# A change to a kernel

A Trainium2 kernel in Tile for eight cores. Each change is traced through the code before it is run; then its result is given, and at the end why.

## The inputs

From the reference program:

~~~python
kernel_name = 'mk_prb_d1_jaxref_r8_1b6516'
~~~

The reference program's inputs, by name, type and shape, before any split over the cores:

~~~text
L0_attn_hidden_states: bfloat16 [8, 256, 256]
L0_attn_W_in: bfloat16 [256, 8512]
L0_attn_conv_w: bfloat16 [4352, 4]
L0_attn_conv_b: bfloat16 [4352]
L0_attn_A: bfloat16 [64]
L0_attn_D: bfloat16 [64]
L0_attn_dt_bias: bfloat16 [64]
L0_attn_norm_w: bfloat16 [4096]
L0_attn_W_out: bfloat16 [4096, 256]
L0_ffn_W1: bfloat16 [6, 1024, 256]
L0_ffn_B1: bfloat16 [6, 1024]
L0_ffn_W2: bfloat16 [6, 256, 1024]
L0_ffn_B2: bfloat16 [6, 256]
L0_ffn_LN_G: bfloat16 [5, 256]
L0_ffn_LN_B: bfloat16 [5, 256]
~~~

## The kernel

This version passes the check below.

~~~python
import numpy as np
import ml_dtypes
import concourse.bass as bass
import concourse.tile as tile
from concourse import mybir
from concourse.replica_groups import PhysicalAddress, get_dma_mask_from_physical, logical_to_physical_core_id
BF = mybir.dt.bfloat16
F32 = mybir.dt.float32
AF = mybir.ActivationFunctionType
OP = mybir.AluOpType
GROUPS = [list(range(8))]
EPS = 1e-5
def input_shard_spec():
    c8 = ("core_a", "core_b", "hbm")
    return {
        "L0_attn_hidden_states": (c8, None, None),
        "L0_ffn_W1": (None, c8, None),
        "L0_ffn_W2": (None, None, c8),
    }
def _consts():
    p = np.arange(128)
    ident = np.eye(128, dtype=np.float32)
    mask = (p[:, None] <= p[None, :]).astype(np.float32)
    neg = np.where(p[:, None] < p[None, :], -1e30, 0.0).astype(np.float32)
    sel = np.zeros((128, 8), np.float32)
    for i in range(128):
        if i % 32 < 24:
            sel[i, i % 8] = -1.0
    return np.concatenate([ident, mask, sel, neg], axis=1).astype(ml_dtypes.bfloat16)
LAT = 0.12
def _patterns():
    hi = (np.arange(512) % 128 >= 64).astype(np.float32)
    c = np.ones((128, 512), np.float32)
    c[27::32] = -1e30 * hi
    lo = np.broadcast_to((np.arange(256) % 128 < 64).astype(np.float32), (64, 256))
    return c.astype(ml_dtypes.bfloat16), np.ascontiguousarray(lo).astype(ml_dtypes.bfloat16)
class Job:
    __slots__ = ("eng", "cost", "fn", "deps", "alloc", "free", "prio", "aset", "batch", "lat", "end", "start", "n")
    def __init__(self, eng, cost, fn, deps, alloc, free, prio, aset, batch, lat):
        self.eng, self.cost, self.fn, self.deps = eng, cost, fn, [d for d in deps if d is not None]
        self.alloc, self.free, self.prio, self.aset, self.batch, self.lat = alloc, free, prio, aset, batch, lat
        self.end = self.start = None
class Plan:
    def __init__(self, slots):
        self.jobs = []
        self.slots = {k: [0.0] * n for k, n in slots.items()}
        self.left = {}
    def job(self, eng, cost, fn, deps=(), alloc=(), free=(), prio=50, aset=None, batch=None, lat=LAT):
        j = Job(eng, cost, fn, deps, alloc, free, prio, aset, batch, lat)
        j.n = len(self.jobs)
        self.jobs.append(j)
        if batch is not None:
            self.left[batch] = self.left.get(batch, 0) + 1
        return j
    def run(self):
        t_eng = {}
        cur_set, lock, mode = None, None, None
        todo, outs, wait, rdy = [], {}, {}, {}
        for j in self.jobs:
            ds = set(j.deps)
            wait[j] = len(ds)
            for d in ds:
                outs.setdefault(d, []).append(j)
            if not ds:
                todo.append(j)
                rdy[j] = 0.0
        order = []
        while todo:
            best = {}
            for j in todo:
                est = max(t_eng.get(j.eng, 0.0), rdy[j])
                ok = True
                for p in j.alloc:
                    if not self.slots[p]:
                        ok = False
                        break
                    est = max(est, min(self.slots[p]))
                if not ok:
                    continue
                key = est
                if j.eng == "P" and j.aset != mode:
                    key = est + 0.1
                if j.eng == "A":
                    if lock is not None and j.batch != lock and j.aset is not None:
                        continue
                    if j.aset is not None and j.aset != cur_set and j.batch is None:
                        key = est + 1.5
                b = best.get(j.eng)
                now = t_eng.get(j.eng, 0.0)
                k = (max(key, now + 0.15), j.prio, j.n)
                if b is None or k < b[0]:
                    best[j.eng] = (k, est, j)
            assert best, [(j.n, j.eng) for j in todo][:20]
            k, est, j = min(best.values(), key=lambda v: (v[1], v[0]))
            cost = j.cost
            if j.eng == "A" and j.aset is not None and j.aset != cur_set:
                cost += 1.29
                cur_set = j.aset
            if j.eng == "P" and j.aset != mode:
                cost += 0.11
                mode = j.aset
            if j.batch is not None:
                self.left[j.batch] -= 1
                lock = j.batch if self.left[j.batch] else None
            for p in j.alloc:
                self.slots[p].remove(min(self.slots[p]))
            j.start = est
            j.end = est + cost
            t_eng[j.eng] = j.end
            for p in j.free:
                self.slots[p].append(j.end + j.lat)
            todo.remove(j)
            order.append(j)
            for o in outs.get(j, ()):
                wait[o] -= 1
                if not wait[o]:
                    rdy[o] = max([0.0] + [d.end + (d.lat if d.eng != o.eng else 0.02) for d in o.deps])
                    todo.append(o)
        self.finish = max(j.end for j in order)
        for j in order:
            if j.fn is not None:
                j.fn()
        return order
def bc(ap, shape):
    return ap.to_broadcast(shape)
def kernel(tc: tile.TileContext, ins: dict, outs: list) -> None:
    nc = tc.nc
    V, S, G, T = nc.vector, nc.scalar, nc.gpsimd, nc.tensor
    x_in = ins["L0_attn_hidden_states"]
    Wi = ins["L0_attn_W_in"]
    out = outs[0]
    csg_d, ilo_d = (nc.inline_tensor(a, name=n) for a, n in zip(_patterns(), ("csg_d", "ilo_d")))
    cst_d = nc.inline_tensor(_consts(), name="cst_d")
    from contextlib import ExitStack
    es = ExitStack()
    with es:
        P = es.enter_context(tc.tile_pool(name="persist", bufs=1))
        WP = es.enter_context(tc.tile_pool(name="wp", bufs=5))
        R2 = es.enter_context(tc.tile_pool(name="rot", bufs=2))
        H1 = es.enter_context(tc.tile_pool(name="hp", bufs=1))
        DG = es.enter_context(tc.tile_pool(name="dgp", bufs=8))
        R3 = es.enter_context(tc.tile_pool(name="rot3", bufs=3))
        DR = es.enter_context(tc.tile_pool(name="dr", bufs=1, space=bass.MemoryType.DRAM))
        BIG = es.enter_context(tc.tile_pool(name="big", bufs=2, space=bass.MemoryType.PSUM))
        MED = es.enter_context(tc.tile_pool(name="med", bufs=2, space=bass.MemoryType.PSUM))
        FF = es.enter_context(tc.tile_pool(name="ff", bufs=2, space=bass.MemoryType.PSUM))
        SSDP = lambda n: 60 + 2 * n
        plan = Plan({"WP": 5, "BIG": 2, "MED": 2, "FF": 2, "u": 3, "E": 3, "g1": 3, "dg": 8, "M": 2, "h": 1})
        J = plan.job
        pe = lambda cols: cols * 0.52e-3
        def pt(shape, dt, name):
            return P.tile(shape, dt, name=name)
        x0 = pt([128, 2, 256], BF, "x0")
        cst = pt([128, 392], BF, "cst")
        ident = cst[:, 0:128]
        mask = cst[:, 128:256]
        sel = cst[:, 256:264]
        neg = cst[:, 264:392]
        st1 = pt([124, 128], BF, "st1")
        st2 = pt([34, 512], BF, "st2")
        st3 = pt([10, 128], BF, "st3")
        Ah = pt([64, 1], BF, "Ah")
        dtb = pt([64, 1], BF, "dtb")
        Dbc = pt([128, 64], BF, "Dbc")
        b2 = pt([6, 256], BF, "b2")
        w1s = pt([128, 6, 256], BF, "w1s")
        w2s = pt([128, 6, 2, 128], BF, "w2s")
        w16 = pt([128, 2, 320], BF, "w16")
        wo = pt([128, 32, 256], BF, "wo")
        ones = pt([128, 1], BF, "ones")
        zt = pt([128, 512], BF, "zt")
        neghalf = pt([128, 1], F32, "neghalf")
        identf = pt([64, 64], F32, "identf")
        xn = pt([128, 2, 256], BF, "xn")
        xnT = pt([128, 2, 256], BF, "xnT")
        pc = pt([128, 134], F32, "pc")
        cw = pt([128, 34, 4], BF, "cw")
        Dc = pt([128, 32], F32, "Dc")
        mine = [pt([128, 2, 4, 128], BF, f"mine{i}") for i in range(3)]
        wff = [pt([128, 8, 2, 4, 128], BF, f"wff{i}") for i in range(3)]
        dtT = pt([64, 256], F32, "dtT")
        Af = pt([64, 1], F32, "Af")
        cs = pt([64, 256], F32, "cs")
        spl = pt([64, 3, 256], BF, "spl")
        csg = pt([128, 2, 256], BF, "csg")
        mov = pt([128, 2, 8, 256], BF, "mov")
        dtt = pt([128, 2, 64], F32, "dtt")
        xT = pt([128, 34, 256], BF, "xT")
        dtx = pt([128, 2, 4096], BF, "dtx")
        cbm = pt([128, 3, 128], BF, "cbm")
        sz = pt([128, 32, 256], BF, "sz")
        fin0 = pt([128, 2, 256], F32, "fin0")
        fin = pt([128, 2, 256], BF, "fin")
        csd = DR.tile([8, 4, 8, 256], BF, name="csd")
        yg = sz
        sq = xT
        b1c = pc[:, 0:48]
        cbc = pc[:, 48:82]
        nwc = pc[:, 82:114]
        gc = pc[:, 114:124]
        lbc = pc[:, 124:134]
        SP = nc.sync
        DL = 1.6
        gate = [None]
        def dma(**kw):
            ins_ = SP.dma_start(**kw)
            if gate[0] is not None:
                tc.add_manual_dep(ins_.ins, gate[0].name, mybir.DependencyInfo(
                    mybir.DependencyClass.Sync, mybir.DependencyReason.DATA), reason="send first")
                gate[0] = None
        def load(kb, fn, deps=(), alloc=(), prio=50, eng="SP", n=1):
            return J(eng, max(kb / 330.0, 0.75 * n), fn, deps, alloc, (), prio, lat=DL)
        j_x = load(128, lambda: dma(out=x0[:], in_=x_in[0].rearrange("(a p) d -> p a d", p=128)), prio=0)
        j_cst = load(100, lambda: dma(out=cst[:], in_=cst_d[:, :]), prio=1)
        small = []
        def ld_small():
            q = nc.scalar
            q.dma_start(st2[:], ins["L0_attn_conv_w"][:, :].rearrange("(r p) k -> r (p k)", p=128))
            q.dma_start(st1[48:82, :], ins["L0_attn_conv_b"][:].rearrange("(r p) -> r p", p=128))
            q.dma_start(st1[0:48, :], ins["L0_ffn_B1"][:, :].rearrange("i (r p) -> (i r) p", p=128))
            q.dma_start(st1[82:114, :], ins["L0_attn_norm_w"][:].rearrange("(r p) -> r p", p=128))
            q.dma_start(st1[114:124, :], ins["L0_ffn_LN_G"][:, :].rearrange("i (r p) -> (i r) p", p=128))
            q.dma_start(st3[:], ins["L0_ffn_LN_B"][:, :].rearrange("i (r p) -> (i r) p", p=128))
            q.dma_start(dtb[:], ins["L0_attn_dt_bias"][:].rearrange("(p o) -> p o", o=1))
            q.dma_start(Ah[:], ins["L0_attn_A"][:].rearrange("(p o) -> p o", o=1))
        j_sm = J("A", 0.6, ld_small, prio=0, lat=6.2)
        def ld_w12(j):
            dma(out=w2s[:, 2 * j:2 * j + 2].rearrange("p i a h -> p (i a) h"),
                in_=ins["L0_ffn_W2"][2 * j:2 * j + 2].rearrange("i (a p) h -> p (i a) h", p=128))
            dma(out=w1s[:, 2 * j:2 * j + 2], in_=ins["L0_ffn_W1"][2 * j:2 * j + 2].rearrange("i h d -> h i d"))
        Wv = Wi[:, :].rearrange("(a p) c -> p a c", p=128)
        wc = {}
        def ld_w(c):
            if c == 16:
                t = w16
                n = 320
            else:
                t = WP.tile([128, 2, 512], BF, tag="w", name="w")
                n = 512
            dma(out=t[:], in_=Wv[:, :, c * 512:c * 512 + n])
            wc[c] = t
        j_w = {}
        j_w12 = {}
        chunks = []
        ORD = [0, 2, 1, 3, 4, 6, 5, 7]
        for g in ORD:
            chunks += [8 + g, g]
        def ldw(c, prio):
            j_w[c] = load(264 if c < 16 else 165, lambda: ld_w(c), alloc=["WP"] if c < 16 else [], prio=prio)
        ldw(16, 3)
        j_w12[0] = load(264, lambda: ld_w12(0), prio=2, n=2)
        for k in range(4):
            ldw(chunks[k], 4 + k)
        j_b2 = load(6, lambda: dma(out=b2[:], in_=ins["L0_ffn_B2"][:, :]), prio=9)
        j_w12[1] = load(264, lambda: ld_w12(1), prio=9, n=2)
        for k in range(4, 8):
            ldw(chunks[k], 6 + k)
        j_w12[2] = load(264, lambda: ld_w12(2), prio=15, n=2)
        for k in range(8, 16):
            ldw(chunks[k], 12 + k)
        j_D = load(32, lambda: dma(out=Dbc[:], in_=ins["L0_attn_D"][:].partition_broadcast(128)), prio=17)
        j_wo = []
        for k in range(4):
            def f(k=k):
                dma(out=wo[:, 8 * k:8 * k + 8, :], in_=
                             ins["L0_attn_W_out"][1024 * k:1024 * (k + 1), :].rearrange("(r p) d -> p r d", p=128))
            j_wo.append(load(524, f, prio=40 + k))
        def consts():
            V.memset(ones[:], 1.0)
            V.memset(neghalf[:], -0.5)
            V.memset(zt[:], 0.0)
        j_c0 = J("V", 0.25, consts, prio=0)
        def f_warm():
            wt = BIG.tile([128, 2, 512], F32, tag="big", name="warm")
            for k in range(10):
                T.matmul(wt[:, k % 2, :], zt[:, 0:128], zt[:], start=True, stop=True)
        J("P", 4.3, f_warm, [j_c0], ["BIG"], ["BIG"], prio=0)
        def f_csg():
            dma(out=csg[:], in_=csg_d[:, :].rearrange("p (r t) -> p r t", r=2))
            dma(out=csd[:, 3, :, :], in_=ilo_d[:, :].rearrange("(g e) t -> g e t", g=8))
        j_csg = J("SP", 1.6, f_csg, prio=16)
        j_c1 = J("V", 0.1, lambda: V.tensor_copy(identf[:], cst[0:64, 0:64]), [j_cst], prio=5)
        def ve_of(var_ap, tag, scale):
            ve = R3.tile([128, 1], F32, tag="ve" + tag, name="ve")
            V.tensor_scalar(ve[:], var_ap, scale, EPS, OP.mult, OP.add)
            return ve
        def pow_of(ve, tag):
            rs = R3.tile([128, 1], F32, tag="rs" + tag, name="rs")
            G.tensor_tensor(rs[:], ve[:], neghalf[:], OP.pow)
            return rs
        def layernorm_jobs(src, dst, deps, prio, free=(), src_fn=None):
            box = {}
            def f1():
                s = src()
                st = R3.tile([128, 6], F32, tag="bst", name="bst")
                V.bn_stats(st[:], s)
                ag = R3.tile([128, 2], F32, tag="bag", name="bag")
                V.bn_aggr(ag[:], st[:])
                box["ag"] = ag
                box["ve"] = ve_of(ag[:, 1:2], "l", 1.0)
            def f2():
                box["rs"] = pow_of(box["ve"], "l")
            def f3():
                V.tensor_scalar(dst(), src(), box["ag"][:, 0:1], box["rs"][:], OP.subtract, OP.mult)
            a = J("V", 0.73, f1, deps, prio=prio)
            b = J("G", 0.51, f2, [a], prio=prio)
            return J("V", 0.45, f3, [b], free=free, prio=prio)
        j_xnT = []
        for a in range(2):
            ln = layernorm_jobs(lambda a=a: x0[:, a, :], lambda a=a: xn[:, a, :], [j_x, j_c0], 1)
            box = {}
            def ft(a=a, box=box):
                tp = FF.tile([128, 2, 128], BF, tag="ff", name="tp")
                for d in range(2):
                    T.transpose(tp[:, d, :], xn[:, a, 128 * d:128 * d + 128], ident)
                box["tp"] = tp
            jt = J("P", 0.2, ft, [ln, j_cst], ["FF"], prio=1)
            j_xnT.append(J("V", 0.25, lambda a=a, box=box: V.tensor_copy(xnT[:, :, 128 * a:128 * a + 128], box["tp"][:]),
                           [jt], free=["FF"], prio=1))
        def vecs():
            vp = MED.tile([128, 512], BF, tag="med", name="vp")
            T.transpose(vp[:, 0:124], st1[:, :], ident[0:124, 0:124])
            T.transpose(vp[:, 124:134], st3[:, :], ident[0:10, 0:10])
            st2v = st2[:].rearrange("r (p k) -> r k p", k=4)
            for k in range(4):
                T.transpose(vp[:, 134 + 34 * k:168 + 34 * k], st2v[:, k, :], ident[0:34, 0:34])
            B["vp"] = vp
        B = {}
        j_vp = J("P", 0.4, vecs, [j_sm, j_cst], ["MED"], prio=2)
        def vecs2():
            vp = B["vp"]
            V.tensor_copy(cw[:].rearrange("p r k -> p k r"), vp[:, 134:270].rearrange("p (k r) -> p k r", k=4))
            V.tensor_copy(pc[:], vp[:, 0:134])
        j_pc = J("V", 0.45, vecs2, [j_vp], free=["MED"], prio=2)
        def dcs():
            Dv = Dbc[:].rearrange("p (c two) -> p two c", two=2)
            V.tensor_copy(Dc[0:64, :], Dv[0:64, 0, :])
            V.tensor_copy(Dc[64:128, :], Dv[64:128, 1, :])
        j_dc = J("V", 0.3, dcs, [j_sm, j_D], prio=60)
        cc = es.enter_context(tc.collective(replica_groups=GROUPS, shared_outs=[w[:] for w in wff], sems=3)) if False else None
        j_ff = []
        bcs = {}
        for j in range(3):
            last = None
            cps = []
            for l in range(2):
                box = {}
                def f1(j=j, l=l, box=box):
                    i = 2 * j + l
                    wp = MED.tile([128, 4, 128], BF, tag="med", name="wp")
                    for d in range(2):
                        T.transpose(wp[:, d, :], w1s[:, i, 128 * d:128 * d + 128], ident)
                        T.transpose(wp[:, 2 + d, :], w2s[:, i, d, :], ident)
                    box["wp"] = wp
                def f2(j=j, l=l, box=box):
                    V.tensor_copy(mine[j][:, l], box["wp"][:])
                jt = J("P", 0.28, f1, [j_w12[j], j_cst], ["MED"], prio=3)
                cps.append(J("V", 0.35, f2, [jt], free=["MED"], prio=3))
            def ft(j=j):
                if j == 0:
                    B["cc_cm"] = tc.collective(replica_groups=GROUPS, shared_outs=[w[:] for w in wff], sems=3)
                    B["cc"] = B["cc_cm"].__enter__()
                c = B["cc"]
                inc = c.remote_dma_broadcast_einops(
                    wff[j][:].rearrange("p r l k h -> p r (l k h)"),
                    mine[j][:].rearrange("p l k h -> p (l k h)"),
                    remote_sem=c.sems[j], repeat="R p f -> S p R f")
                gate[0] = c.last_trigger.ins if hasattr(c.last_trigger, "ins") else c.last_trigger
                c.wait_inc(c.sems[j], inc, acquire=[wff[j][:]])
                if j == 2:
                    B["cc_cm"].__exit__(None, None, None)
            cuts = (3, 8, 12)
            jt = J("G", 0.2, ft, cps + [j_w[chunks[cuts[j] - 1]]], prio=0)
            j_ff.append(J("SP", 6.2, None, [jt], prio=0, lat=1.2))
            for c in chunks[cuts[j]:]:
                j_w[c].deps.append(j_ff[j])
            if j < 2:
                j_w12[j + 1].deps.append(j_ff[j])
            if j == 0:
                for jj in [j_b2, j_D] + j_wo:
                    jj.deps.append(j_ff[0])
        def f_dt():
            dps = MED.tile([64, 256], F32, tag="med", name="dps")
            for a in range(2):
                T.matmul(dps[:], w16[:, a, 256:320], xnT[:, a, :], start=a == 0, stop=a == 1)
            B["dps"] = dps
        j_dt = J("P", pe(512), f_dt, j_xnT + [j_w[16]], ["MED"], prio=4)
        j_sp = J("A", 0.36, lambda: S.activation(dtT[:], B["dps"][:], AF.Softplus, bias=dtb[:]), [j_dt, j_sm],
                 free=["MED"], prio=1, aset="P")
        def f_cs():
            dA = R3.tile([64, 256], F32, tag="g1", name="dA")
            V.tensor_copy(Af[:], Ah[:])
            V.tensor_scalar(dA[:], dtT[:], Af[:], None, OP.mult)
            V.tensor_tensor_scan(cs[:], bc(ones[0:64, 0:1], [64, 256]), dA[:], 0.0, OP.mult, OP.add)
            r1 = R3.tile([64, 256], F32, tag="g1", name="r1")
            r2 = R3.tile([64, 256], F32, tag="g1", name="r2")
            V.tensor_copy(spl[:, 0, :], cs[:])
            V.tensor_tensor(r1[:], cs[:], spl[:, 0, :], OP.subtract)
            V.tensor_copy(spl[:, 1, :], r1[:])
            V.tensor_tensor(r2[:], r1[:], spl[:, 1, :], OP.subtract)
            V.tensor_copy(spl[:, 2, :], r2[:])
        j_cs = J("V", 2.9, f_cs, [j_sp, j_sm], prio=20)
        def f_csd():
            cv = csd[:].rearrange("(q r) s e t -> q r s e t", r=2)
            for s in range(3):
                dma(out=csd[:, s, :, :], in_=spl[:, s, :])
            for q in range(4):
                dma(out=mov[32 * q + 24:32 * q + 28, :, :, :].rearrange("p r e t -> p r (e t)"),
                    in_=cv[q].rearrange("r s e t -> s r (e t)"))
                dma(out=csg[32 * q:32 * q + 24, :, :], in_=cv[q, :, 0:3].rearrange("r s e t -> (s e) r t"))
        def f_mov(r):
            G.tensor_copy(mov[:, r], bc(sel.unsqueeze(2), [128, 8, 256]))
        j_mv = [J("G", 1.9, lambda r=r: f_mov(r), [j_cst, j_ff[0]] + j_xnT, prio=45) for r in range(2)]
        j_csd = J("SP", 8.2, f_csd, [j_cs, j_csg] + j_mv, prio=30, lat=2.0)
        def f_dtp():
            dtp = MED.tile([128, 2, 64], F32, tag="med", name="dtp")
            for c in range(2):
                T.transpose(dtp[:, c, :], dtT[:, 128 * c:128 * c + 128], identf[:])
            B["dtp"] = dtp
        j_dtp = J("P", 0.5, f_dtp, [j_sp, j_c1], ["MED"], prio=5)
        j_dtt = J("V", 0.25, lambda: V.tensor_copy(dtt[:], B["dtp"][:]), [j_dtp], free=["MED"], prio=5)
        cur = [xnT]
        cur_j = j_xnT
        j_fin0 = []
        FP = 10
        for i in range(6):
            box = {}
            w = wff[i // 2]
            l = i % 2
            gel = []
            for hp in range(4):
                def f1(i=i, hp=hp, box=box, w=w, l=l):
                    if hp == 0:
                        box["cur"] = cur[0]
                        box["h"] = H1.tile([128, 8, 256], BF, tag="h", name="h")
                    ph = FF.tile([128, 2, 256], F32, tag="ff", name="ph")
                    for e in range(2):
                        for d in range(2):
                            T.matmul(ph[:, e, :], w[:, 2 * hp + e, l, d, :], box["cur"][:, d, :], start=d == 0, stop=d == 1)
                    box[hp] = ph
                def f2(i=i, hp=hp, box=box):
                    for e in range(2):
                        rr = 2 * hp + e
                        S.activation(box["h"][:, rr, :], box[hp][:, e, :], AF.Gelu, bias=b1c[:, 8 * i + rr:8 * i + rr + 1])
                jm = J("P", pe(1024), f1, list(cur_j) + [j_ff[i // 2]], ["FF"] + (["h"] if hp == 0 else []), prio=FP)
                gel.append(J("A", 0.72, f2, [jm, j_pc], free=["FF"], prio=FP, aset="G", batch=i))
            nj = []
            for a in range(2):
                bx = {}
                def f3(i=i, a=a, box=box, bx=bx, w=w, l=l):
                    ts = slice(128 * a, 128 * a + 128)
                    if a == 0:
                        cur[0] = R2.tile([128, 2, 256], BF, tag="cur", name="cur") if i < 5 else None
                    box["nxt"] = cur[0]
                    po = FF.tile([128, 256], F32, tag="ff", name="po")
                    T.matmul(po[:], bc(ident[0:6, i:i + 1], [6, 128]), b2[:], start=True, stop=False)
                    for d in range(2):
                        T.matmul(po[:, 128 * d:128 * d + 128], box["cur"][:, d, ts], ident, start=False, stop=False,
                                 skip_group_check=True)
                    for rr in range(8):
                        T.matmul(po[:], box["h"][:, rr, ts], w[:, rr, l, 2:4, :].rearrange("p a b -> p (a b)"),
                                 start=False, stop=rr == 7)
                    bx["po"] = po
                jm = J("P", 1.5, f3, gel + [j_b2], ["FF"], ["h"] if a == 1 else (), prio=FP)
                if i < 5:
                    def fd(bx=bx):
                        if "xh" not in bx:
                            bx["xh"] = R2.tile([128, 256], BF, tag="xh", name="xh")
                        return bx["xh"][:]
                    ln = layernorm_jobs(lambda bx=bx: bx["po"][:], fd, [jm], FP, free=["FF"])
                    def f4(bx=bx):
                        tp = FF.tile([128, 2, 128], BF, tag="ff", name="tp")
                        for d in range(2):
                            T.transpose(tp[:, d, :], bx["xh"][:, 128 * d:128 * d + 128], ident)
                        bx["tp"] = tp
                    def f5(i=i, a=a, bx=bx, box=box):
                        ts = slice(128 * a, 128 * a + 128)
                        for d in range(2):
                            V.tensor_scalar(box["nxt"][:, d, ts], bx["tp"][:, d, :], gc[:, 2 * i + d:2 * i + d + 1],
                                            lbc[:, 2 * i + d:2 * i + d + 1], OP.mult, OP.add)
                    jt = J("P", pe(256), f4, [ln], ["FF"], prio=FP)
                    nj.append(J("V", 0.62, f5, [jt], free=["FF"], prio=FP))
                else:
                    def f6(a=a, bx=bx):
                        V.tensor_tensor(fin0[:, a, :], bx["po"][:], x0[:, a, :], OP.add)
                    j_fin0.append(J("V", 0.35, f6, [jm], free=["FF"], prio=FP))
            cur_j = nj
        def wcol(col, a, n=128):
            c = col // 512
            return wc[c][:, a, col - 512 * c:col - 512 * c + n]
        def conv_group(cts, prio):
            n = len(cts)
            box = {}
            c = 8 + cts[0] // 4
            def f1():
                up = BIG.tile([128, 4, 256], F32, tag="big", name="up")
                for e, ct in enumerate(cts):
                    for a in range(2):
                        T.matmul(up[:, e, :], wcol(4096 + 128 * ct, a), xnT[:, a, :], start=a == 0, stop=a == 1)
                box["up"] = up
            def f2():
                u = R3.tile([128, 4, 260], BF, tag="u", name="u")
                V.memset(u[:, :, 0:4], 0.0)
                V.tensor_copy(u[:, 0:n, 4:260], box["up"][:, 0:n, :])
                box["u"] = u
            j1 = J("P", pe(512 * n), f1, j_xnT + [j_w[c]], ["BIG"], ["WP"] if c < 16 else (), prio=prio)
            j2 = J("V", 0.1 + 0.27 * n, f2, [j1], ["u"], ["BIG"], prio=prio)
            js, jms = [], []
            for e, ct in enumerate(cts):
                def f3(e=e, ct=ct):
                    dg = DG.tile([128, 4, 128], BF, tag="dg", name="dg")
                    G.tensor_tensor(dg[:], bc(ident.unsqueeze(1), [128, 4, 128]),
                                    bc(cw[:, ct, :].unsqueeze(2), [128, 4, 128]), OP.mult)
                    box["dg", e] = dg
                def f4(e=e, ct=ct):
                    if e == 0:
                        box["cp"] = BIG.tile([128, 4, 256], F32, tag="big", name="cp")
                    for k in range(4):
                        T.matmul(box["cp"][:, e, :], box["dg", e][:, k, :], box["u"][:, e, k + 1:k + 257],
                                 start=k == 0, stop=k == 3)
                def f5(e=e, ct=ct):
                    S.activation(xT[:, ct, :], box["cp"][:, e, :], AF.Silu, bias=cbc[:, ct:ct + 1])
                jd = J("G", 1.0, f3, [j_pc], ["dg"], prio=prio)
                last = e == n - 1
                jm = J("P", pe(1024), f4, [jd, j2] + jms[-1:], ["BIG"] if e == 0 else (), ["dg"] + (["u"] if last else []), prio=prio - 1)
                jms.append(jm)
                js.append(J("A", 0.36, f5, [jm], free=["BIG"] if last else (), prio=prio, aset="S"))
            if cts[0] >= 32:
                return js
            def f6():
                tp = MED.tile([128, 2, 512], BF, tag="med", name="xtp")
                for c_ in range(2):
                    for e, ct in enumerate(cts):
                        T.transpose(tp[:, c_, 128 * e:128 * e + 128], xT[:, ct, 128 * c_:128 * c_ + 128], ident)
                box["tp"] = tp
            def f7():
                c0 = cts[0]
                V.tensor_tensor(
                    dtx[:, :, 128 * c0:128 * c0 + 512].rearrange("p c (h q) -> p c h q", q=64),
                    box["tp"][:].rearrange("p c (h q) -> p c h q", q=64),
                    bc(dtt[:, :, 2 * c0:2 * c0 + 8].unsqueeze(3), [128, 2, 8, 64]), OP.mult)
            jt = J("P", pe(1024), f6, js, ["MED"], prio=prio - 1)
            return J("V", 1.15, f7, [jt, j_dtt], free=["MED"], prio=prio)
        def z_group(zg, prio):
            box = {}
            def f1():
                zp = BIG.tile([128, 4, 256], F32, tag="big", name="zp")
                for e in range(4):
                    for a in range(2):
                        T.matmul(zp[:, e, :], wcol(512 * zg + 128 * e, a), xnT[:, a, :], start=a == 0, stop=a == 1)
                box["zp"] = zp
            def f2():
                S.activation(sz[:, 4 * zg:4 * zg + 4, :], box["zp"][:], AF.Silu)
            j1 = J("P", pe(2048), f1, j_xnT + [j_w[zg]], ["BIG"], ["WP"], prio=prio)
            return J("A", 0.91, f2, [j1], free=["BIG"], prio=prio, aset="S")
        j_bc = conv_group([32, 33], 21)
        def f_cb():
            cbp = MED.tile([128, 3, 128], F32, tag="med", name="cbp")
            BT = xT[:, 32, :]
            CT = xT[:, 33, :]
            for b, (jc, ic) in enumerate([(0, 0), (1, 1), (0, 1)]):
                T.matmul(cbp[:, b, :], BT[:, 128 * jc:128 * jc + 128], CT[:, 128 * ic:128 * ic + 128], start=True, stop=True)
            B["cbp"] = cbp
        def f_cb2():
            cbp = B["cbp"]
            V.tensor_tensor(cbm[:, 0:2, :], cbp[:, 0:2, :], bc(mask.unsqueeze(1), [128, 2, 128]), OP.mult)
            V.tensor_copy(cbm[:, 2, :], cbp[:, 2, :])
        j_cb = J("P", pe(384), f_cb, j_bc, ["MED"], prio=30)
        j_cbm = J("V", 0.55, f_cb2, [j_cb], free=["MED"], prio=30)
        j_cv, j_z = {}, {}
        for k, g in enumerate(ORD):
            j_cv[g] = conv_group([4 * g + e for e in range(4)], 22 + 4 * k)
            j_z[g] = z_group(g, 23 + 4 * k)
        j_nw = []
        for k8 in range(4):
            def f(k8=k8):
                for k in range(8 * k8, 8 * k8 + 8):
                    V.tensor_scalar(wo[:, k, :], wo[:, k, :], nwc[:, k:k + 1], None, OP.mult)
            j_nw.append(J("V", 1.57, f, [j_wo[k8], j_pc], prio=70))
        j_o = []
        acc = {}
        def ssd_unit(r, qp, half, prio):
            Ms = {}
            mj = []
            qs = (2 * qp, 2 * qp + 1)
            for b, (jc, ic) in enumerate([(0, 0), (1, 1), (0, 1)]):
                box = {}
                def f1(b=b, jc=jc, ic=ic, box=box):
                    lp = BIG.tile([128, 2, 512], F32, tag="big", name="lp")
                    K = 28 if b < 2 else 27
                    for qi in range(2):
                        q = 2 * qp + qi
                        T.matmul(lp[:, qi, :], csg[32 * q:32 * q + K, r, 128 * jc:128 * jc + 128],
                                 mov[32 * q:32 * q + K, r, 4 * half:4 * half + 4, 128 * ic:128 * ic + 128],
                                 start=True, stop=b == 2)
                    if b < 2:
                        for qi in range(2):
                            ps = slice(64 * qi, 64 * qi + 64)
                            lv = lp[:, qi, :].rearrange("p (e i) -> p e i", e=4)
                            for jh in range(2):
                                T.matmul(lv[64 * jh:64 * jh + 64, :, 64 * jh:64 * jh + 64], neg[ps, 64 * qi:64 * qi + 64],
                                         bc(ident[ps, 64 * qi:64 * qi + 64].unsqueeze(1), [64, 4, 64]),
                                         start=False, stop=True)
                    box["lp"] = lp
                def f2(b=b, box=box):
                    E = R3.tile([128, 8, 128], BF, tag="E", name="E")
                    S.activation(E[:], box["lp"][:].rearrange("p q (e i) -> p (q e) i", e=4), AF.Exp)
                    box["E"] = E
                def f3(b=b, box=box):
                    M = R2.tile([128, 8, 128], BF, tag=f"M{b}", name="M")
                    V.tensor_tensor(M[:], box["E"][:], bc(cbm[:, b, :].unsqueeze(1), [128, 8, 128]), OP.mult)
                    Ms[b] = M
                j1 = J("P", (0.25 if b < 2 else 0) + 0.27, f1, [j_csd], ["BIG"], prio=prio - 1, aset="L")
                j2 = J("A", 0.91, f2, [j1], ["E"], ["BIG"], prio=prio, aset="E")
                mj.append(J("V", 0.6, f3, [j2, j_cbm], ["M"] if b == 0 else (), ["E"], prio=prio))
            for qi in range(2):
                c0 = 8 * qs[qi] + 4 * r + 2 * half
                box = {}
                def f4(qi=qi, c0=c0, box=box):
                    yp = MED.tile([128, 2, 256], F32, tag="med", name="yp")
                    for ci in range(2):
                        for (b, jc, ic, st, sp) in ((0, 0, 0, True, True), (2, 0, 1, True, False), (1, 1, 1, False, True)):
                            for hh in range(2):
                                hd = 2 * (c0 + ci) + hh
                                T.matmul(yp[64 * hh:64 * hh + 64, ci, 128 * ic:128 * ic + 128],
                                         dtx[:, jc, 64 * hd:64 * hd + 64],
                                         Ms[b][:, 4 * qi + 2 * ci + hh, :], start=st, stop=sp)
                    box["yp"] = yp
                def f5(c0=c0, box=box):
                    g1 = R3.tile([128, 2, 256], BF, tag="g1", name="g1")
                    for ci in range(2):
                        V.scalar_tensor_tensor(g1[:, ci, :], xT[:, c0 + ci, :], Dc[:, c0 + ci:c0 + ci + 1],
                                               box["yp"][:, ci, :], OP.mult, OP.add)
                    V.tensor_tensor(yg[:, c0:c0 + 2, :], g1[:], sz[:, c0:c0 + 2, :], OP.mult)
                def f6(c0=c0):
                    G.tensor_tensor(sq[:, c0:c0 + 2, :], yg[:, c0:c0 + 2, :], yg[:, c0:c0 + 2, :], OP.mult)
                def f7(c0=c0):
                    first = "op0" not in acc
                    if first:
                        for a in range(2):
                            t = FF.tile([128, 512], F32, tag="ff", name=f"op{a}")
                            acc[f"op{a}"] = t
                            T.matmul(t[:, 0:257], zt[:, 0:128], zt[:, 0:257], start=True, stop=False)
                    for k in (c0, c0 + 1):
                        for a in range(2):
                            ts = slice(128 * a, 128 * a + 128)
                            T.matmul(acc[f"op{a}"][:, 0:256], yg[:, k, ts], wo[:, k, :], start=False, stop=False,
                                     skip_group_check=True)
                def f8(c0=c0):
                    for k in (c0, c0 + 1):
                        for a in range(2):
                            T.matmul(acc[f"op{a}"][:, 256:257], sq[:, k, 128 * a:128 * a + 128], ones[:],
                                     start=False, stop=False, skip_group_check=True)
                g0 = c0 // 4
                j4 = J("P", pe(768), f4, mj + [j_cv[g0]], ["MED"], ["M"] if qi == 1 else (), prio=prio - 1, aset="Y")
                j5 = J("V", 1.25, f5, [j4, j_z[g0], j_dc], free=["MED"], prio=prio)
                j6 = J("G", 1.11, f6, [j5], prio=prio)
                j7 = J("P", pe(1024), f7, [j5, j_nw[c0 // 8]] + j_fin0 + j_o[:1], ["FF", "FF"] if not j_o else (), prio=prio + 20)
                j_o.append(j7)
                j_sq.append(J("P", 0.12, f8, [j6, j_o[0]], prio=prio + 21))
        j_sq = []
        n = 0
        for qp in range(2):
            for r in range(2):
                for half in range(2):
                    ssd_unit(r, qp, half, SSDP(n))
                    n += 1
        rs_ = {}
        def f_ss():
            for a in range(2):
                T.matmul(acc[f"op{a}"][:, 0:257], zt[:, 0:128], zt[:, 0:257], start=False, stop=True)
        j_ss = J("P", 0.3, f_ss, j_sq + j_o, prio=90)
        j_f = []
        for a in range(2):
            def f1(a=a):
                rs_["ve", a] = ve_of(acc[f"op{a}"][:, 256:257], "o", 1.0 / 4096)
            def f2(a=a):
                rs_[a] = pow_of(rs_["ve", a], "o")
            def f3(a=a):
                V.scalar_tensor_tensor(fin[:, a, :], acc[f"op{a}"][:, 0:256], rs_[a][:], fin0[:, a, :], OP.mult, OP.add)
            j1 = J("V", 0.07, f1, [j_ss])
            j2 = J("G", 0.5, f2, [j1])
            j_f.append(J("V", 0.4, f3, [j2] + j_o + j_fin0))
        every = wff[0][:].rearrange("p r l k h -> p (r l k h)")[:, 0:4096].rearrange("p (r f) -> p r f", r=8)
        def f_out():
            with tc.collective(replica_groups=GROUPS, shared_outs=[every], sems=1) as cc:
                (recv,) = cc.sems
                for arm in tc.SwitchCoreId([mybir.EngineType.Pool], n=128):
                    rank = arm.logical % 8
                    if rank == 0:
                        cc.wait_entry_barrier(synchronizes=[every])
                        G.tensor_copy(every[:, 0, :], fin[:].rearrange("p a d -> p (a d)"))
                        n = sum(get_dma_mask_from_physical(logical_to_physical_core_id(arm.logical + k), arm.pa.phys).bit_count()
                                for k in range(1, 8))
                        cc.wait_inc(recv, n, acquire=[every])
                    else:
                        dst = logical_to_physical_core_id(arm.logical - rank)
                        pa = PhysicalAddress.from_phys(dst, node_id=arm.node_id_4)
                        cc.remote_dma(every[:, rank, :], fin[:].rearrange("p a d -> p (a d)"), remote_sem=recv,
                                      pid=pa.pnc, routing_id=pa.rid,
                                      dma_engine_mask=get_dma_mask_from_physical(arm.pa.phys, dst))
        J("G", 5.0, f_out, j_f)
        ET = mybir.EngineType
        with tc.manual_schedule(engines={ET.PE, ET.Activation, ET.DVE, ET.SP, ET.Pool}):
            order = plan.run()
        nc.sync.dma_start(out.rearrange("r (a p) d -> p r a d", p=128),
                          every.rearrange("p r (a d) -> p r a d", a=2))
~~~

## The check

Each version is built for the chip and then run in the instruction-level simulator with its race detector on. The run must end, and the outputs must be finite and agree with the reference within bounds. A version can fail by a data race, a semaphore race, a deadlock, NaN or inf, wrong values, a read of memory that it has not written, or a refusal by the build. The simulator fills memory that was never written with NaN and refuses most reads of bytes that still belong to an earlier tile. Tile gives a tile its slot at its first write; tiles of one tag take their slots in the order in which the code first writes them, while other ready work may be reordered; a deadlock over slots is found when the kernel is built. The race detector takes semaphore waits and drains, with what follows from them, as order. Queue order serves between TensorE's matmuls and transposes, except in the row-tile case below; on another engine it does not order a compute instruction's write after an earlier compute instruction's read, whatever the distance. It also counts as data races, when nothing orders them, two engines on one PSUM bank and 32-partition quadrant, reads included; two matmuls from different row tiles of one tiling mode into one bank and quadrant; and two Pool instructions in which different Q7 cores both read or both write the same 16 partitions, the cores being counted from each operand's start partition. A wait on an engine's compute instruction covers its earlier compute instructions. Most reads of SBUF or PSUM bytes last written under another tensor's name are refused, padding included.

## Change 1, to the kernel above

~~~diff
--- before.py
+++ after.py
@@ -64,6 +64,15 @@
             if not ds:
                 todo.append(j)
                 rdy[j] = 0.0
+        bl = {}
+        import sys
+        sys.setrecursionlimit(10000)
+        def lev(j):
+            if j not in bl:
+                bl[j] = j.cost + max([0.0] + [lev(o) + (j.lat if o.eng != j.eng else 0.0) for o in outs.get(j, ())])
+            return bl[j]
+        for j in self.jobs:
+            lev(j)
         order = []
         while todo:
             best = {}
@@ -87,7 +96,7 @@
                         key = est + 1.5
                 b = best.get(j.eng)
                 now = t_eng.get(j.eng, 0.0)
-                k = (max(key, now + 0.15), j.prio, j.n)
+                k = (max(key, now + 0.15), -bl[j] if j.eng in "VA" else j.prio, j.n)
                 if b is None or k < b[0]:
                     best[j.eng] = (k, est, j)
             assert best, [(j.n, j.eng) for j in todo][:20]
~~~

### Trace

1. The hunks.
 - Hunk 1 adds `bl`, a recursive `lev(j)`: job cost plus the longest cost/latency path to a sink through `outs`. It touches no buffer, bank or semaphore.
 - Hunk 2 replaces `j.prio` by `-bl[j]` in the sort key for engines "V" and "A". That alters the order in which VectorE and ScalarE jobs call `fn`. Affected tags include `M0/M1/M2`, `E`, `u`, `g1`, `med`, `big` and `ff`. P, G and SP keep `j.prio`.

2. Does `lev` itself fail? `outs` is filled before it runs, `deps` edges are acyclic, and the recursion limit is 10000. Each value is memoised. This hunk closes on `if j not in bl`.

3. Is an unlisted dependency lost on V? `consts` writes `ones`, which `f_cs` reads without listing `j_c0`. `j_c0` is the only V job with `rdy[j] = 0.0`, so it stays first. `f_cs` uses three `g1` tiles without an alloc, but every `f5` of the SSD follows `j_csd`, which depends on `j_cs`. Both are closed.

4. Does a conv group free BIG too early? `free=["BIG"] if last` hangs on the ScalarE job of e=3. All four `js` have cost 0.36 and the same successor `jt`, so their `bl` are equal, and `j.n` keeps e=0..3 in order. The `jms[-1:]` chain also makes e=0 ready first. For the four Gelu jobs of a batch, equal `bl` and `j.n` act likewise, and each frees its own FF.

5. LayerNorm tags `bst`, `bag`, `vel` and `rsl` have 3 buffers and no plan slot. Layer i+1 depends on both halves of layer i, so two sets are live at most. Closed by `cur_j = nj`.

6. SSD tiles: `M = R2.tile(... tag=f"M{b}")` has 2 slots per b. The plan guards only b=0: `["M"] if b == 0 else ()`. The slot returns when `j4` with qi=1 is ordered. `f4` takes MED (2 slots), which `j5` on V frees. Can V order M1 of unit n+2 ahead of an `f5` that `f4` of unit n needs?

7. Old key: `f5` of unit n has prio 60+2n and `f3` of unit n+2 has 64+2n, so the older unit's `f5` won when both were ready. New key: an `f3` adds 0.6 + 0.12 + 0.40 (f4) + 0.12 on top of an `f5`. Apart from the first unit's extra path through `j_o[0]`, units share one tail, so a later unit's `f3` has about 1.2 more `bl` than an earlier unit's `f5`. The preference is inverted.

8. Does backlog on V occur? Per unit V needs 3×0.6 + 2×1.25 = 4.3, while A needs 3×0.91 = 2.73. V is the slower engine, so E tiles queue up, bounded by 3 E slots.

9. Steady state by hand, with M of units 2 and 3 written and the two yp slots held by (u1,q0) and (u1,q1). E of u4 b=0 is ready, but its `f3` is skipped because M has no slot. V takes `f5(u1,q0)`, 1.25 long; meanwhile E of u4 b=1 finishes. That `f5` frees one MED and `f4(u2,q0)` takes it. Now V has `f5(u1,q1)` and `f3(u4,b=1)` ready, and the second needs no M slot in the plan. Its `bl` is larger, so it is ordered first.

10. What then runs? Writing M1 of u4 needs a slot from u2 or u3. M1 of u2 is released by `f4(u2,q1)`. That needs a yp slot: one is held by (u1,q1) until `f5(u1,q1)`, the other by (u2,q0) until its `f5`. Both lie behind the M1 write on V's queue, whose order is set inside `tc.manual_schedule` with DVE listed. The cycle is M1(u4) → `f4(u2,q1)` → `f5(u1,q1)` → M1(u4). VectorE's order is fixed by `tc.manual_schedule`, so nothing overtakes.

11. Does the planner catch it? `assert best` sees feasible jobs: `f5(u1,q1)` is ordered later, MED is freed, and the plan finishes. Only the real slots expose the cycle.

12. Remaining places: `u`, `dg` and `BIG` are guarded by plan slots on each allocation. P and G keep their order and conv groups tie mostly by `j.n`, so no second cycle is evident. xT reuse as `sq` stays behind `j5`.

13. Weighing: data hazards follow program order, so stale values are unlikely. Exact times depend on FFN and conv jobs sharing V, so the tie in step 9 is not certain for one given unit. Eight units with V behind give it several chances. The forecast is a slot deadlock over the unguarded M1/M2 tiles, found at build.

Verdict before the run: it deadlocks (chance of passing: 21 in 100).

### Result

The version deadlocked.

~~~text
concourse.bass_interp.DeadlockException: Deadlock detected!
Tile M_1769 (needed by I-1770, InstTensorTensor from kernel.py::620) is waiting for a slot of tag 'M1' of pool 'rot' (bufs=2); all of that tag's slots are held by M_1655, M_1705.
Tile E_1802 (needed by I-1803, InstActivation from kernel.py::616) is waiting for a slot of tag 'E' (without tag= or offset=, a tile's tag is its name) of pool 'rot3' (bufs=3); all of that tag's slots are held by E_1739, E_1749, E_1762.
Tile yp_1807 (needed by I-1808, InstMatmult from kernel.py::634) is waiting for a slot of tag 'med' of pool 'med' (bufs=2); all of that tag's slots are held by yp_1708, yp_1771.
If the tiles on a line above must be live at the same time, raise bufs= for their tag or give some of them another tag.
Core 0, ins I-1785, InstTensorScalarPtr from kernel.py::641 deadlocked waiting for instruction I-1770, InstTensorTensor from kernel.py::620 to start in instruction I-1785
Core 0, ins I-1786, InstTensorScalarPtr from kernel.py::641 deadlocked waiting for instruction I-1785, InstTensorScalarPtr from kernel.py::641 to start in instruction I-1786
Core 0, ins I-1787, InstTensorTensor from kernel.py::643 deadlocked waiting for instruction I-1786, InstTensorScalarPtr from kernel.py::641 to complete in instruction I-1787
Core 0, ins I-1787, InstTensorTensor from kernel.py::643 deadlocked waiting for instruction I-1785, InstTensorScalarPtr from kernel.py::641 to complete in instruction I-1787
Core 0, ins I-1805, InstTensorTensor from kernel.py::620 deadlocked waiting for instruction I-1787, InstTensorTensor from kernel.py::643 to start in instruction I-1805
Core 0, ins I-1806, InstTensorTensor from kernel.py::645 deadlocked waiting for instruction I-1786, InstTensorScalarPtr from kernel.py::641 to complete in instruction I-1806
Core 0, ins I-1806, InstTensorTensor from kernel.py::645 deadlocked waiting for instruction I-1787, InstTensorTensor from kernel.py::643 to complete in instruction I-1806
[cut]
~~~

## Trying a fix

Steps 9 and 10 found it. M_1769 (I-1770, tag 'M1') finds M_1655 and M_1705 live; I-1785, an `f5` at line 641, waits behind I-1770; yp_1807 finds yp_1708 and yp_1771 holding 'med'. The plan must count `M1` and `M2` as it counts `M0`.

~~~diff
--- before.py
+++ after.py
@@ -155,5 +155,5 @@
         FF = es.enter_context(tc.tile_pool(name="ff", bufs=2, space=bass.MemoryType.PSUM))
         SSDP = lambda n: 60 + 2 * n
-        plan = Plan({"WP": 5, "BIG": 2, "MED": 2, "FF": 2, "u": 3, "E": 3, "g1": 3, "dg": 8, "M": 2, "h": 1})
+        plan = Plan({"WP": 5, "BIG": 2, "MED": 2, "FF": 2, "u": 3, "E": 3, "g1": 3, "dg": 8, "M0": 2, "M1": 2, "M2": 2, "h": 1})
         J = plan.job
         pe = lambda cols: cols * 0.52e-3
@@ -622,5 +622,5 @@
                 j1 = J("P", (0.25 if b < 2 else 0) + 0.27, f1, [j_csd], ["BIG"], prio=prio - 1, aset="L")
                 j2 = J("A", 0.91, f2, [j1], ["E"], ["BIG"], prio=prio, aset="E")
-                mj.append(J("V", 0.6, f3, [j2, j_cbm], ["M"] if b == 0 else (), ["E"], prio=prio))
+                mj.append(J("V", 0.6, f3, [j2, j_cbm], [f"M{b}"], ["E"], prio=prio))
             for qi in range(2):
                 c0 = 8 * qs[qi] + 4 * r + 2 * half
@@ -662,5 +662,5 @@
                                      start=False, stop=False, skip_group_check=True)
                 g0 = c0 // 4
-                j4 = J("P", pe(768), f4, mj + [j_cv[g0]], ["MED"], ["M"] if qi == 1 else (), prio=prio - 1, aset="Y")
+                j4 = J("P", pe(768), f4, mj + [j_cv[g0]], ["MED"], ["M0", "M1", "M2"] if qi == 1 else (), prio=prio - 1, aset="Y")
                 j5 = J("V", 1.25, f5, [j4, j_z[g0], j_dc], free=["MED"], prio=prio)
                 j6 = J("G", 1.11, f6, [j5], prio=prio)
~~~

Each M write is now ordered only after the `f4` with qi=1 that frees its slot, hence after the `f5` that this `f4` needs. No tile is added, so space is unchanged. The new risk lies in the planner: blocked `f3` jobs can fill three E slots and then two BIG slots before a conv or z group gets one, which would trip `assert best`. Conv and z keep better priorities on P and units 6 and 7 are last, so a pass is likelier. Chance of passing: 79 in 100.

The patched version passed the check.

The run confirms that plan slots for all three M tags build and pass; it was not run on a chip. The patch cures the fault and keeps the `-bl[j]` key; a blocked `f3` may no longer be ordered early. No planner failure followed. "must count" is too strong: tying the b=1 and b=2 writes behind b=0's would also do. "Each M write" omits each tag's first two writes, which need no freed slot.

## Why change 1 failed

The deciding rule is that VectorE keeps its planned order, so a write waiting for a slot holds back every later job there; this comes from the message, where an `f5` waits for an M1 write to start. Before the change, the plan gave M1 and M2 no slots either. Only `j.prio`, rising by 2 per unit, put an older unit's `f5` first when both were ready.

On a chip. The build stops while the instructions are being ordered, so no program exists and nothing reaches a chip.

The trace in hindsight. Steps 6 to 10 decided it. Recounted, step 7's lead is 1.24 and step 8's loads are 4.3 and 2.73; both hold. Step 7's exception for the first unit is empty: after an `f5`, the path through `j_o[0]` and another `f7` counts 0.12 + 2×0.53 before `f_ss`, less than the 0.12 + 1.11 + 0.12 + 0.12 through `f6` and `f8`, so the first unit has the same tail.

Step 12 is false in "P and G keep their order": only their key stays `j.prio`; readiness, and so their order, moves with V and A.

The exact units and times in step 9 were a guess. The message settles step 13's doubt, without naming the units: an M1 write was ordered ahead of an `f5`. The patched version keeps the inverted preference of step 7 and still passes, so the unguarded slots were enough to mend. The trace named no second fault, and none showed.

To carry over. When a planner's sort key changes, check each rotating tag that the plan does not allocate (here M1 and M2 among them) for a write that can now be queued ahead of an older job on its own engine that must run before the write's slot is freed, directly or, as here, through a job on another engine.
